# A change to a kernel

A Trainium2 kernel in raw Bass. Each change is traced through the code before it is run; then its result is given, and at the end why.

## The inputs

From the reference program:

~~~python
kernel_name = 'mk_early_fusion_d1_tok_img768_r4_a2e494'
~~~

The reference program's inputs, by name, type and shape:

~~~text
x: float32 [64, 1, 96, 96]
txt: float32 [64, 128, 192]
L0_tok_W: float32 [192, 256]
L0_attn_ln_g: float32 [192]
L0_attn_ln_b: float32 [192]
L0_attn_W_qkv: float32 [192, 576]
L0_attn_b_qkv: float32 [576]
L0_attn_qn_g: float32 [16]
L0_attn_qn_b: float32 [16]
L0_attn_kn_g: float32 [16]
L0_attn_kn_b: float32 [16]
L0_attn_W_proj: float32 [192, 192]
L0_attn_b_proj: float32 [192]
L0_ffn_gumbel_weights: float32 [3]
L0_ffn_n1l_g: float32 [192]
L0_ffn_n1l_b: float32 [192]
L0_ffn_n1s_g: float32 [192]
L0_ffn_n1s_b: float32 [192]
L0_ffn_w_qkv: float32 [192, 576]
L0_ffn_w_proj: float32 [192, 192]
L0_ffn_b_proj: float32 [192]
L0_ffn_n2l_g: float32 [192]
L0_ffn_n2l_b: float32 [192]
L0_ffn_n2s_g: float32 [192]
L0_ffn_n2s_b: float32 [192]
L0_ffn_w_fc1: float32 [192, 768]
L0_ffn_b_fc1: float32 [768]
L0_ffn_w_fc2: float32 [768, 192]
L0_ffn_b_fc2: float32 [192]
~~~

## The kernel

This version passes the check below. Parts that the changes do not touch are left out, as marked.

~~~python
from contextlib import ExitStack
import concourse.bass as bass
from concourse import mybir
F32 = mybir.dt.float32
F16 = mybir.dt.float16
ALU = mybir.AluOpType
ACT = mybir.ActivationFunctionType
AX_X = mybir.AxisListType.X
BATCH = 64
IMG = 36
TXT = 128
SEQ = IMG + TXT
D = 192
H = 12
HD = D // H
# ... lines 16 to 18 left out
PAIRS = BATCH // 2
LARGE = PAIRS // 2
KEEP = (D, D // 2, D // 3)
P = 128
C = 3
# ... lines 24 to 26 left out
LO = D - P
BLK = 64
NPT = H // 2
HG = 3
NHG = H // HG
TILES = C * NHG
WS = 64.0
# ... lines 34 to 38 left out
def at(n, per, k):
    if isinstance(n, int):
        return n * per + k
    j, off = n
    return j * (2 * per) + (off * per + k)
def later(n, k):
    return not isinstance(n, int) or n >= k
def build(nc, a):
    ctx = ExitStack()
    with ctx:
        def sb(name, shape, dt=F32):
            return ctx.enter_context(nc.sbuf_tensor(name, shape, dt))
        def sem(name):
            return ctx.enter_context(nc.semaphore(name))
        def sems(name):
            return [sem(f"{name}{i}") for i in range(2)]
        h1_dram = nc.dram_tensor("h1_scratch", [PAIRS, P, C * D], F32, kind="Internal").ap()
        x2_dram = nc.dram_tensor("x2_scratch", [PAIRS, P, C * D], F32, kind="Internal").ap()
        bank = [ctx.enter_context(nc.psum_tensor(f"bank{i}", [P, 512], F32)) for i in range(8)]
        SM = [bank[0], bank[1]]
# ... lines 59 to 64 stand in the diff
            return half(TP[b])[:, 0:NPT * SEQ].rearrange("p (t s) -> p t s", t=NPT)
        idf = sb("idf", [P, P])
        idh = sb("idh", [P, P], F16)
        ones = sb("ones", [P, P])
        neghalf = sb("neghalf", [P, 72])
        tokw = sb("tokw", [P, 2, D])
        w_qkv = {k: sb(f"w_qkv_{k}", [P, 4, 3 * D], F16) for k in ("A", "L", "S")}
        w_prj = {k: sb(f"w_prj_{k}", [P, 4, D], F16) for k in ("A", "L", "S")}
        w_fc1 = {k: sb(f"w_fc1_{k}", [P, 4, HID], F16) for k in ("L", "S")}
        w_fc2 = [sb(f"w_fc2_{i}", [P, NHT, k]) for i, k in enumerate((D,) + KEEP)]
        b_qkv = {k: sb(f"b_qkv_{k}", [P, 3 * D]) for k in ("A", "L", "S")}
        b_prj = {k: sb(f"b_prj_{k}", [P, D]) for k in ("A", "L", "S")}
# ... lines 77 to 83 left out
        hin = [sb(f"hin{i}", [P, C, D]) for i in range(2)]
# ... lines 85 to 89 left out
        xn = sb("xn", [P, C, D])
        xs = sb("xs", [P, C, 3 * P], F16)
        xt = sb("xt", [P, C, 3, P], F16)
        resx = [sb(f"resx{i}", [P, C, D]) for i in range(2)]
        resb = [sb(f"resb{i}", [P, C, D]) for i in range(2)]
        qk = sb("qk", [P, 2, C, D])
# ... lines 96 to 101 stand in the diff
        kT = sb("kT", [P, NPT, 2 * SEQ], F16)
        v1 = [sb(f"v1_{i}", [P, C, H, 32]) for i in range(2)]
        negmax = sb("negmax", [P, C, H])
        probs = sb("probs", [P, C, H, SEQ])
        oT = sb("oT", [P, 3, C, P])
        rden = sb("rden", [P, C, H])
        on = sb("on", [P, C, D])
        os_ = sb("os_", [P, C, 3 * P], F16)
        ou = sb("ou", [P, C, 3, P], F16)
# ... lines 111 to 132 left out
        s_tokin, s_hin = sems("tokens_loaded"), sems("h1_loaded")
        s_tokmm, s_toksb = sem("tok_multiplied"), sem("tok_copied")
        s_stats, s_aggr, s_ve, s_rstd = sem("stats"), sem("aggr"), sem("var_eps"), sem("rstd")
        s_xn, s_resx, s_resb = sem("xn_ready"), sem("resx_ready"), sem("resb_ready")
# ... lines 137 to 142 stand in the diff
        s_sc, s_mx = sem("scores_for_max"), sem("max_taken")
        s_mh, s_ml = sem("max_hi"), sem("max_lo")
        s_qmpe, s_qm = sem("shifted_q_transposed"), sem("shifted_qT_ready")
        s_st, s_ex = sem("scores_for_exp"), sem("exp_done")
        s_otpe, s_ot = sem("pv_multiplied"), sem("oT_copied")
        s_onpe, s_rden, s_on = sem("o_transposed"), sem("denominators"), sem("o_normed")
        s_ohi, s_olo, s_oupe, s_ou = sem("o_hi"), sem("o_lo"), sem("ou_transposed"), sem("ou_ready")
        s_ype, s_y = sem("proj_multiplied"), sem("attention_added")
        s_stored = sems("attention_stored")
        s_mx2, s_mh1 = sems("mlp_x2_loaded"), sems("mlp_h1_loaded")
        m_stats, m_aggr, m_ve, m_rstd = sem("m_stats"), sem("m_aggr"), sem("m_var_eps"), sem("m_rstd")
        m_xn, m_hi, m_lo, m_tpe, m_t = sem("m_xn"), sem("m_hi"), sem("m_lo"), sem("m_transposed"), sem("mT_ready")
        m_r1, m_res = sem("m_res_half"), sem("m_res")
# ... lines 156 to 182 stand in the diff
            base = 0 if k == "A" else PAIRS
            return n - base if isinstance(n, int) else n[0] * 2 + (n[1] - base)
        def run_mlp(eng, mstep):
# ... lines 186 to 195 left out
        def at_parity(n, per):
            return per * (n // 2 + 1) if isinstance(n, int) else n[0] * per + per * (n[1] // 2 + 1)
# ... lines 198 to 208 left out
        def _(sp):
# ... lines 210 to 233 left out
            for i, (g, b) in enumerate((("attn_qn_g", "attn_qn_b"), ("attn_kn_g", "attn_kn_b"))):
                load(tmpw[:, 1, 32 * i:32 * i + HD], a[g].partition_broadcast(P))
                load(tmpw[:, 1, 32 * i + HD:32 * i + 2 * HD], a[b].partition_broadcast(P))
            def index(p):
# ... lines 238 to 243 stand in the diff
                    sp.dma_start(hin[u][:, 0:2, :], txt).then_inc(s_tokin[u], 16)
# ... lines 245 to 268 stand in the diff
                p = index(m if isinstance(m, int) else m[0] * 2 + m[1])
                for dst, src, s in ((x2in, x2_dram, s_mx2), (h1in, h1_dram, s_mh1)):
                    sp.dma_start(dst[u][:, :, :].rearrange("p c d -> p (c d)"),
# ... lines 272 to 289 left out
        def _(pool):
# ... lines 291 to 308 left out
            pool.wait_ge(s_idm, 3)
            nc.gpsimd.memset(ks[:, :, 2 * HD:2 * HD + 2], 1.0)
            for t in v1:
# ... lines 312 to 346 stand in the diff
            def mres(m, u, k):
                for s in (s_mx2, s_mh1):
                    pool.wait_ge(s[u], at_parity(m, 16))
# ... lines 350 to 357 left out
            def mstep(m, u, kb, kf):
                if kf:
                    mfront(plus(m, 1), 1 - u)
                mres(m, u, kb)
            mfront(0, 0)
# ... lines 363 to 389 stand in the diff
                    act.wait_ge(s_qk, at(n, C, C))
                if later(n, 1):
                    act.wait_ge(s_ktpe, at(plus(n, -1), 2, 2))
                src = qk[:, 1, :, :].rearrange("p c (h d) -> p (c h) d", h=H).unsqueeze(2)
                nc.scalar.activation(ks[:, :, 0:2 * HD].rearrange("p g (r d) -> p g r d", r=2),
                                     src.to_broadcast([P, C * H, 2, HD]), ACT.Copy).then_inc(s_khi, 1)
                if later(n, 1):
                    act.wait_ge(s_qmpe, at(plus(n, -1), 2, 2))
                src = qk[:, 0, :, :].rearrange("p c (h d) -> p (c h) d", h=H).unsqueeze(2)
# ... lines 399 to 459 stand in the diff
                    act.wait_ge(m_tpe, at(plus(m, -1), 2, 2))
                nc.scalar.activation(xs[:, :, 0:D], xn[:, :, :], ACT.Copy).then_inc(m_hi, 1)
# ... lines 462 to 478 left out
        def _(dve):
# ... lines 480 to 554 left out
            def norm_stats(n, h, s_st, s_ag, s_v, lanes):
# ... lines 556 to 562 left out
                for lane, (mul, add) in enumerate(lanes):
                    V.tensor_scalar(ve[:, lane, :], mv[:, :, 1], mul, add, ALU.mult, ALU.add).then_inc(s_v, 1)
            def lows(n, src, dst, s_hi, s_lo):
                dve.wait_ge(s_hi, at(n, 1, 1))
                V.tensor_tensor(dst[:, :, D:2 * P], src[:, :, P:D], dst[:, :, P:D],
# ... lines 568 to 580 stand in the diff
                for c in range(C):
# ... lines 582 to 625 stand in the diff
                V.tensor_tensor(qk[:, :, :, :], qk[:, :, :, :],
                                gains[:, :, :].unsqueeze(2).to_broadcast([P, 2, C, D]),
                                ALU.mult).then_inc(s_qkg, 1)
                dve.wait_ge(s_qkg, at(n, 1, 1))
# ... lines 630 to 636 stand in the diff
                                ALU.subtract).then_inc(s_klo, 1)
                dve.wait_ge(s_qhi, at(n, 1, 1))
                V.scalar_tensor_tensor(out=qs[:, :, HD:2 * HD],
# ... lines 640 to 650 stand in the diff
                    rows = P if c < 2 else IMG_END
                    dve.wait_ge(s_sc, at(n, TILES, t + 1))
                    V.tensor_reduce(out=negmax[0:rows, c, heads_of(g)],
                                    in_=SM[t % 2][0:rows, 0:HG * SEQ].rearrange("p (h s) -> p h s", h=HG),
                                    op=ALU.max, axis=AX_X, negate=True).then_inc(s_mx, 1)
            def shift(n):
                dve.wait_ge(s_mx, at(n, TILES, TILES))
                nm = negmax[:, :, :].rearrange("p c h -> p (c h)")
# ... lines 659 to 727 stand in the diff
                dve.wait_ge(m_rstd, at(m, 1, 1))
                if later(m, 1):
# ... lines 730 to 759 left out
        def _(pe):
# ... lines 761 to 782 left out
            def split_product(out, lhs, w, cols):
                for i, (t, slot) in enumerate(((0, 0), (0, 1), (2, 0), (1, 2), (1, 3))):
                    last = mm(out, lhs[:, t, :], w[:, slot, cols], start=i == 0, stop=i == 4)
                return last
# ... lines 787 to 794 left out
            def transposes_heads(src, s_inc, before):
                for b in range(2):
                    before(b)
                    r = IMG_AT[b]
                    for t in range(NPT):
                        tr(half(TP[b])[:, t * SEQ:t * SEQ + TXT],
                           src[:, H * b + 2 * t:H * b + 2 * t + 2, :].rearrange("p a k -> p (a k)"), idh[:, :])
                    for t in range(NPT):
                        last = tr(half(TP[b])[:, t * SEQ + TXT:(t + 1) * SEQ],
# ... lines 804 to 862 stand in the diff
                        r = BLK * (h % 2)
                        cols = slice(i * SEQ, (i + 1) * SEQ)
                        for b in ((c,) if c < 2 else (0, 1)):
# ... lines 866 to 868 left out
                                m = IMG_END
                            q = 0 if c < 2 else IMG_AT[b]
# ... lines 871 to 958 stand in the diff
                def before(i):
                    if later(m, 1):
                        pe.wait_ge(m_t, at(plus(m, -1), 2, 2))
# ... lines 962 to 1042 left out
~~~

## The check

Each version is built for the chip and then run in the instruction-level simulator with its race detector on. The run must end, and the outputs must be finite and agree with the reference within bounds. A version can fail by a data race, a semaphore race, a deadlock, NaN or inf, wrong values, a read of memory that it has not written, or a refusal by the build. The simulator fills memory that was never written with NaN and refuses most reads of bytes that still belong to an earlier tile.

## Change 1, to the kernel above

~~~diff
--- before.py
+++ after.py
@@ -59,6 +59,10 @@
         SE = [bank[2], bank[3]]
         TP = [bank[4], bank[5]]
         G0, G1 = bank[6], bank[7]
+        QK_BANK = (G0, G1, G0)
+        V_BANK = ((G1, 0), (G1, D), (G0, 0))
+        O_BANK = (SE[0], SE[1], SE[0])
+        Y_BANK = ((SE[1], 0), (SE[1], D), (SE[0], 0))
         def half(b):
             return b[:, :].bitcast(F16)
         def item(b):
@@ -96,6 +100,7 @@
         sq = sb("sq", [P, 2, C, D])
         hvar = sb("hvar", [P, 72])
         hrstd = sb("hrstd", [P, 72])
+        newton = sb("newton", [P, 72])
         qs = sb("qs", [P, C * H, BLK], F16)
         ks = sb("ks", [P, C * H, BLK], F16)
         qT = sb("qT", [P, NPT, 2 * SEQ], F16)
@@ -137,6 +142,7 @@
         s_xhi, s_xlo, s_xtpe, s_xt = sem("x_hi"), sem("x_lo"), sem("x_transposed"), sem("xT_ready")
         s_qkmm, s_qk, s_vmm, s_v = sem("qk_multiplied"), sem("qk_copied"), sem("v_multiplied"), sem("v_copied")
         s_sq, s_hvar, s_hve, s_hrstd = sem("qk_squared"), sem("head_var"), sem("head_var_eps"), sem("head_rstd")
+        s_hln, s_newton = sem("head_log"), sem("head_rstd_refined")
         s_qkn, s_qkg, s_qkb = sem("qk_normed"), sem("qk_gained"), sem("qk_shifted")
         s_qhi, s_khi, s_qlo, s_klo, s_mz = sem("q_hi"), sem("k_hi"), sem("q_lo"), sem("k_lo"), sem("shift_cleared")
         s_ktpe, s_kt, s_qtpe, s_qt = sem("k_transposed"), sem("kT_ready"), sem("q_transposed"), sem("qT_ready")
@@ -156,27 +162,27 @@
         m_f1, m_g, m_f2, m_y = sem("fc1_multiplied"), sem("gelu_done"), sem("fc2_multiplied"), sem("mlp_added")
         s_out = sems("output_stored")
         block = ctx.enter_context(nc.Block())
+        UNITS = 2 * PAIRS
         def kind(n):
+            if not 0 <= n < UNITS:
+                return None
             return "A" if n < PAIRS else "L" if n < PAIRS + LARGE else "S"
-        def run_steps(eng, front, step):
-            front(0, 0, "A")
-            n = 0
-            last = 2 * PAIRS - 1
-            while n <= last:
+        def run_steps(eng, step):
+            n = -2
+            while n <= UNITS:
+                kinds = [kind(n + i) for i in (-1, 0, 1, 2)]
                 end = n
-                while end < last and kind(end + 1) == kind(n):
+                while [kind(end + i) for i in (-1, 0, 1, 2)] == kinds:
                     end += 1
-                for _ in range(2 if n == 0 else 0):
-                    step(n, n % 2, kind(n), kind(n + 1))
+                pairs = (end - n) // 2
+                if n < 2 or n % 2 or pairs < 2:
+                    step(n, n % 2, *kinds)
                     n += 1
-                pairs = (end - n) // 2
-                with eng.Fori(n // 2, n // 2 + pairs) as j:
-                    for u in range(2):
-                        step((j, u), u, kind(n), kind(n))
-                n += 2 * pairs
-                while n <= end:
-                    step(n, n % 2, kind(n), kind(n + 1) if n < last else None)
-                    n += 1
+                else:
+                    with eng.Fori(n // 2, n // 2 + pairs) as j:
+                        for u in range(2):
+                            step((j, u), u, *kinds)
+                    n += 2 * pairs
         def plus(n, k):
             return n + k if isinstance(n, int) else (n[0], n[1] + k)
         def pair_of(n, k):
@@ -238,6 +244,9 @@
                 return p if isinstance(p, int) else sp.snap(p)
             def load_unit(n, u, k):
                 p = index(pair_of(n, k))
+                if later(n, 2):
+                    sp.wait_ge(s_xn, at(plus(n, -2), C, C))
+                    sp.wait_ge(s_resb, at(plus(n, -2), 1, 1))
                 if k == "A":
                     txt = a["txt"].rearrange("(q b) t d -> q t b d", b=2)[bass.ds(p, 1), :, :, :]\
                         .rearrange("q t b d -> t (q b) d")
@@ -245,24 +254,25 @@
                     xp = a["patches"][bass.ds(p, 1), :, :, :].rearrange("o p t n -> p (o t) n")
                     sp.dma_start(patches[u][:, :, :], xp).then_inc(s_tokin[u], 16)
                 else:
-                    sp.wait_ge(s_stored[u], stored_count(n, u))
+                    sp.wait_ge(s_stored[u], stored_count(n))
                     src = h1_dram[bass.ds(p, 1), :, :].rearrange("o p f -> p (o f)")
                     sp.dma_start(hin[u][:, :, :].rearrange("p c d -> p (c d)"), src).then_inc(s_hin[u], 16)
-            def stored_count(n, u):
+            def stored_count(n):
                 return 16 * (n // 2 + 1 - PAIRS // 2) if isinstance(n, int) else \
                     n[0] * 16 + 16 * (n[1] // 2 + 1 - PAIRS // 2)
-            def front(n, u, k):
-                load_unit(n, u, k)
-            def step(n, u, kb, kf):
-                if kf:
-                    load_unit(plus(n, 1), 1 - u, kf)
-                p = index(pair_of(n, kb))
-                sp.wait_ge(s_y, at(n, 3, 3))
-                dst = h1_dram if kb == "A" else x2_dram
+            def store_unit(n, u, k):
+                p = index(pair_of(n, k))
+                sp.wait_ge(s_y, at(n, C, C))
+                dst = h1_dram if k == "A" else x2_dram
                 sp.dma_start(dst[bass.ds(p, 1), :, :].rearrange("o p f -> p (o f)"),
                              outb[u][:, :, :].rearrange("p c d -> p (c d)")).then_inc(s_stored[u], 16)
+            def step(n, u, ko, kb, kf, kp):
+                if kp:
+                    load_unit(plus(n, 2), u, kp)
+                if ko:
+                    store_unit(plus(n, -1), 1 - u, ko)
             sp.wait_ge(s_zero, 1)
-            run_steps(sp, front, step)
+            run_steps(sp, step)
             for u in range(2):
                 sp.wait_ge(s_stored[u], 16 * PAIRS)
             def mload(m, u):
@@ -312,35 +322,35 @@
                 last = nc.gpsimd.memset(t[:, :, :, HD:HD + 1], 1.0)
             last.then_inc(s_zero, 1)
             pool.wait_ge(s_zero, 1)
-            def front(n, u, k):
+            def power(n):
                 pool.wait_ge(s_ve, at(n, 2, 2))
                 nc.gpsimd.tensor_tensor(rstd[:, :, :], ve[:, :, :],
                                         neghalf[:, 0:2 * C].rearrange("p (a c) -> p a c", a=2),
                                         ALU.pow).then_inc(s_rstd, 1)
+            def residual(n, u, k):
                 if k == "A":
+                    pool.wait_ge(s_tokin[u], at_parity(n, 32))
                     pool.wait_ge(s_toksb, at(n, 1, 1))
-                    pool.wait_ge(s_tokin[u], at_parity(n, 32))
-                    base = hin[u]
                 else:
                     pool.wait_ge(s_resx, resx_count(n))
-                    base = resx[u]
                 if later(n, 2):
-                    pool.wait_ge(s_y, at(plus(n, -2), 3, 3))
-                nc.gpsimd.tensor_tensor(resb[u][:, :, :], base[:, :, :],
+                    pool.wait_ge(s_y, at(plus(n, -2), C, C))
+                nc.gpsimd.tensor_tensor(resb[u][:, :, :], (hin if k == "A" else resx)[u][:, :, :],
                                         b_prj[k][:, :].unsqueeze(1).to_broadcast([P, C, D]),
                                         ALU.add).then_inc(s_resb, 1)
-                if k == "A":
-                    pool.wait_ge(s_hve, at(n, 1, 1))
-                    nc.gpsimd.tensor_tensor(hrstd[:, :], hvar[:, :], neghalf[:, :], ALU.pow).then_inc(s_hrstd, 1)
+            def clear_shift(n):
                 if later(n, 1):
                     pool.wait_ge(s_qmpe, at(plus(n, -1), 2, 2))
                 zero = zeros[:, 0:1].unsqueeze(2).to_broadcast([P, C * H, 2])
                 nc.gpsimd.tensor_tensor(qs[:, :, 2 * HD:2 * HD + 2], zero, zero, ALU.add).then_inc(s_mz, 1)
-            def step(n, u, kb, kf):
-                if kf:
-                    front(plus(n, 1), 1 - u, kf)
+            def step(n, u, ko, kb, kf, kp):
+                if kf:
+                    residual(plus(n, 1), 1 - u, kf)
+                    clear_shift(plus(n, 1))
+                if kp:
+                    power(plus(n, 2))
             pool.wait_ge(s_wv, SETUP_STEPS)
-            run_steps(pool, front, step)
+            run_steps(pool, step)
             def mfront(m, u):
                 pool.wait_ge(m_ve, at(m, 1, 1))
                 nc.gpsimd.tensor_tensor(rstd[:, 0, :], ve[:, 0, :], neghalf[:, 0:C], ALU.pow).then_inc(m_rstd, 1)
@@ -363,27 +373,37 @@
             run_mlp(pool, mstep)
         @block.scalar
         def _(act):
-            def front_tok(n, u, k):
+            def tok_copy(n, u, k):
                 if k != "A":
                     return
                 act.wait_ge(s_tokmm, at(n, 1, 1))
                 if later(n, 2):
-                    act.wait_ge(s_y, at(plus(n, -2), 3, 3))
+                    act.wait_ge(s_xn, at(plus(n, -2), C, C))
+                    act.wait_ge(s_resb, at(plus(n, -2), 1, 1))
                 nc.scalar.activation(hin[u][0:IMG_END, 2, :], G1[0:IMG_END, 0:D], ACT.Copy).then_inc(s_toksb, 1)
-            def front_x(n, u, k):
+            def x_high(n):
                 act.wait_ge(s_xn, at(n, C, C))
                 if later(n, 1):
                     act.wait_ge(s_xtpe, at(plus(n, -1), 2, 2))
                 nc.scalar.activation(xs[:, :, 0:D], xn[:, :, :], ACT.Copy).then_inc(s_xhi, 1)
-                act.wait_ge(s_xtpe, at(n, 2, 2))
-                nc.scalar.activation(xt[:, 2, :, :].rearrange("p t n -> p (t n)"), half(TP[1])[:, 0:3 * P],
-                                     ACT.Copy).then_inc(s_xt, 1)
-            def front_sq(n, u, k):
+            def rows_copy(n, dst, s_pe, s_done, i):
+                c0, cn = ((0, 2), (2, 1))[i]
+                act.wait_ge(s_pe, at(n, 2, i + 1))
+                nc.scalar.activation(dst[:, c0:c0 + cn, :, :].rearrange("p c t n -> p (c t n)"),
+                                     half(TP[i])[:, 0:3 * cn * P], ACT.Copy).then_inc(s_done, 1)
+            def qk_square(n, k):
                 if k != "A":
                     return
                 act.wait_ge(s_qk, at(n, C, C))
                 nc.scalar.activation(sq[:, :, :, :], qk[:, :, :, :], ACT.Square).then_inc(s_sq, 1)
-            def front_hi(n, u, k):
+            def head_power(n, k):
+                if k != "A":
+                    return
+                act.wait_ge(s_hve, at(n, 1, 1))
+                nc.scalar.activation(hrstd[:, :], hvar[:, :], ACT.Ln).then_inc(s_hln, 1)
+                act.wait_ge(s_hln, at(n, 1, 1))
+                nc.scalar.activation(hrstd[:, :], hrstd[:, :], ACT.Exp, scale=-0.5).then_inc(s_hrstd, 1)
+            def qk_high(n, k):
                 if k == "A":
                     act.wait_ge(s_qkb, at(n, 1, 1))
                 else:
@@ -399,61 +419,65 @@
                 dst = qs[:, :, :].rearrange("p g (r d) -> p g r d", d=HD)[:, :, 0:4:3, :]
                 nc.scalar.activation(dst, src.to_broadcast([P, C * H, 2, HD]), ACT.Copy,
                                      scale=SCALE).then_inc(s_qhi, 1)
-            def front_t(n, u, k):
-                act.wait_ge(s_ktpe, at(n, 2, 2))
-                nc.scalar.activation(kT[:, :, SEQ:2 * SEQ], item(1), ACT.Copy).then_inc(s_kt, 1)
-                act.wait_ge(s_qtpe, at(n, 2, 2))
-                nc.scalar.activation(qT[:, :, SEQ:2 * SEQ], item(1), ACT.Copy).then_inc(s_qt, 1)
-            def exps(n):
-                act.wait_ge(s_qmpe, at(n, 2, 2))
-                nc.scalar.activation(qT[:, :, SEQ:2 * SEQ], item(1), ACT.Copy).then_inc(s_qm, 1)
-                for t in range(TILES):
+            def heads_copy(n, dst, s_pe, s_done):
+                act.wait_ge(s_pe, at(n, 2, 2))
+                nc.scalar.activation(dst[:, :, SEQ:2 * SEQ], item(1), ACT.Copy).then_inc(s_done, 1)
+            def exps(n, tiles):
+                for t in tiles:
                     c, g = divmod(t, NHG)
                     rows = P if c < 2 else IMG_END
                     act.wait_ge(s_st, at(n, TILES, t + 1))
-                    if t == 0:
-                        if later(n, 1):
-                            act.wait_ge(s_otpe, at(plus(n, -1), 2, 2))
+                    if t == 0 and later(n, 1):
+                        act.wait_ge(s_otpe, at(plus(n, -1), 2, 2))
                     nc.scalar.activation(probs[0:rows, c, heads_of(g), :],
                                          SE[t % 2][0:rows, 0:HG * SEQ].rearrange("p (h s) -> p h s", h=HG),
                                          ACT.Exp).then_inc(s_ex, 1)
-            def outs(n):
-                for b, bk in enumerate((G1, G0)):
+            def o_copy(n):
+                for b in range(2):
                     act.wait_ge(s_otpe, at(n, 2, b + 1))
-                    if b == 0:
-                        if later(n, 1):
-                            act.wait_ge(s_onpe, at(plus(n, -1), 3, 3))
-                    o = bk[:, 0:3 * SEQ].rearrange("p (g s) -> p g s", g=3)
+                    if b == 0 and later(n, 1):
+                        act.wait_ge(s_onpe, at(plus(n, -1), C, C))
+                    o = SM[b][:, 0:3 * SEQ].rearrange("p (g s) -> p g s", g=3)
                     nc.scalar.activation(oT[:, :, b, :], o[:, :, 0:TXT], ACT.Copy).then_inc(s_ot, 1)
                     nc.scalar.activation(oT[:, :, 2, IMG_AT[b]:IMG_AT[b] + IMG], o[:, :, TXT:SEQ],
                                          ACT.Copy).then_inc(s_ot, 1)
-                act.wait_ge(s_on, at(n, 3, 3))
+            def o_high(n):
+                act.wait_ge(s_on, at(n, C, C))
                 if later(n, 1):
                     act.wait_ge(s_oupe, at(plus(n, -1), 2, 2))
                 nc.scalar.activation(os_[:, :, 0:D], on[:, :, :], ACT.Copy).then_inc(s_ohi, 1)
-                act.wait_ge(s_oupe, at(n, 2, 2))
-                nc.scalar.activation(ou[:, 2, :, :].rearrange("p t n -> p (t n)"), half(TP[1])[:, 0:3 * P],
-                                     ACT.Copy).then_inc(s_ou, 1)
-            def front(n, u, k):
-                front_tok(n, u, k)
-                front_x(n, u, k)
-                front_sq(n, u, k)
-                front_hi(n, u, k)
-                front_t(n, u, k)
-            def step(n, u, kb, kf):
-                nx, v = plus(n, 1), 1 - u
-                if kf:
-                    front_tok(nx, v, kf)
-                    front_x(nx, v, kf)
-                    front_sq(nx, v, kf)
-                exps(n)
-                if kf:
-                    front_hi(nx, v, kf)
-                outs(n)
-                if kf:
-                    front_t(nx, v, kf)
+            def step(n, u, ko, kb, kf, kp):
+                prev, nx, n2 = plus(n, -1), plus(n, 1), plus(n, 2)
+                if kf:
+                    rows_copy(nx, xt, s_xtpe, s_xt, 0)
+                    rows_copy(nx, xt, s_xtpe, s_xt, 1)
+                if ko:
+                    o_high(prev)
+                    rows_copy(prev, ou, s_oupe, s_ou, 0)
+                    rows_copy(prev, ou, s_oupe, s_ou, 1)
+                if kf:
+                    qk_square(nx, kf)
+                if kb:
+                    heads_copy(n, qT, s_qmpe, s_qm)
+                    exps(n, range(0, 4))
+                if kf:
+                    head_power(nx, kf)
+                if kb:
+                    exps(n, range(4, TILES))
+                if kf:
+                    qk_high(nx, kf)
+                if kp:
+                    tok_copy(n2, u, kp)
+                if kb:
+                    o_copy(n)
+                if kf:
+                    heads_copy(nx, kT, s_ktpe, s_kt)
+                if kp:
+                    x_high(n2)
+                if kf:
+                    heads_copy(nx, qT, s_qtpe, s_qt)
             act.wait_ge(s_wv, SETUP_STEPS)
-            run_steps(act, front, step)
+            run_steps(act, step)
             def mfront(m, u):
                 act.wait_ge(m_xn, at(m, C, C))
                 if later(m, 1):
@@ -568,13 +592,14 @@
                                 ALU.subtract).then_inc(s_lo, 1)
                 V.tensor_tensor(dst[:, :, 2 * P:3 * P], src[:, :, 0:P], dst[:, :, 0:P],
                                 ALU.subtract).then_inc(s_lo, 1)
-            def front_x(n, u, k):
+            def x_stats(n, u, k):
                 if k == "A":
                     dve.wait_ge(s_tokin[u], at_parity(n, 32))
                     dve.wait_ge(s_toksb, at(n, 1, 1))
                 else:
                     dve.wait_ge(s_hin[u], hin_count(n))
                 norm_stats(n, hin[u], s_stats, s_aggr, s_ve, ((1.0 + EPS, EPS * EPS), (1.0, EPS)))
+            def x_norm(n, u, k):
                 dve.wait_ge(s_rstd, at(n, 1, 1))
                 if later(n, 1):
                     dve.wait_ge(s_xhi, at(plus(n, -1), 1, 1))
@@ -582,44 +607,51 @@
                     V.tensor_scalar(xn[:, c, :], hin[u][:, c, :], mv[:, c, 0:1], rstd[:, 0, c:c + 1],
                                     ALU.subtract, ALU.mult).then_inc(s_xn, 1)
                 if k != "A":
+                    dve.wait_ge(s_resb, at(plus(n, -2), 1, 1))
                     for c in range(C):
                         V.tensor_scalar(resx[u][:, c, :], hin[u][:, c, :], mv[:, c, 0:1], rstd[:, 1, c:c + 1],
                                         ALU.subtract, ALU.mult).then_inc(s_resx, 1)
                 dve.wait_ge(s_xn, at(n, C, C))
-                lows(n, xn, xs, s_xhi, s_xlo)
-                dve.wait_ge(s_xtpe, at(n, 2, 1))
-                V.tensor_copy(xt[:, 0:2, :, :].rearrange("p c t n -> p (c t n)"),
-                              half(TP[0])[:, 0:6 * P]).then_inc(s_xt, 1)
-            def front_qk(n, u, k, c):
+            def qk_copy(n, k, c):
                 dve.wait_ge(s_qkmm, at(n, C, c + 1))
-                if c == 0:
-                    if later(n, 1):
-                        dve.wait_ge(s_qhi, at(plus(n, -1), 1, 1))
+                if c == 0 and later(n, 1):
+                    dve.wait_ge(s_qhi, at(plus(n, -1), 1, 1))
                 V.scalar_tensor_tensor(out=qk[:, :, c, :],
-                                       in0=G0[:, 0:2 * D].rearrange("p (a d) -> p a d", a=2), scalar=1.0 / WS,
+                                       in0=QK_BANK[c][:, 0:2 * D].rearrange("p (a d) -> p a d", a=2),
+                                       scalar=1.0 / WS,
                                        in1=b_qkv[k][:, 0:2 * D].rearrange("p (a d) -> p a d", a=2),
                                        op0=ALU.mult, op1=ALU.add).then_inc(s_qk, 1)
-            def front_v(n, u, k):
-                for c in range(C):
+            def v_copy(n, u, k, chunks):
+                for c in chunks:
+                    bk, o = V_BANK[c]
                     dve.wait_ge(s_vmm, at(n, 2, 1 if c < 2 else 2))
-                    o = 0 if c != 1 else D
-                    if c == 0:
-                        if later(n, 2):
-                            dve.wait_ge(s_otpe, at(plus(n, -2), 2, 2))
+                    if c == 0 and later(n, 2):
+                        dve.wait_ge(s_otpe, at(plus(n, -2), 2, 2))
                     V.scalar_tensor_tensor(out=v1[u][:, c, :, 0:HD],
-                                           in0=G1[:, o:o + D].rearrange("p (h d) -> p h d", h=H), scalar=1.0 / WS,
+                                           in0=bk[:, o:o + D].rearrange("p (h d) -> p h d", h=H), scalar=1.0 / WS,
                                            in1=b_qkv[k][:, 2 * D:3 * D].rearrange("p (h d) -> p h d", h=H),
                                            op0=ALU.mult, op1=ALU.add).then_inc(s_v, 1)
-            def front_norm(n, u, k):
+            def head_variance(n, k):
                 if k != "A":
                     return
-                heads = qk[:, :, :, :].rearrange("p a c (h d) -> p (a c h) d", h=H)
                 dve.wait_ge(s_sq, at(n, 1, 1))
                 V.tensor_reduce(out=hvar[:, :], in_=sq[:, :, :, :].rearrange("p a c (h d) -> p (a c h) d", h=H),
                                 op=ALU.add, axis=AX_X).then_inc(s_hvar, 1)
                 dve.wait_ge(s_hvar, at(n, 1, 1))
                 V.tensor_scalar(hvar[:, :], hvar[:, :], 1.0 / HD, EPS, ALU.mult, ALU.add).then_inc(s_hve, 1)
+            def head_norm(n, k):
+                if k != "A":
+                    return
+                heads = qk[:, :, :, :].rearrange("p a c (h d) -> p (a c h) d", h=H)
                 dve.wait_ge(s_hrstd, at(n, 1, 1))
+                V.scalar_tensor_tensor(out=newton[:, :], in0=hrstd[:, :], scalar=-0.5, in1=hrstd[:, :],
+                                       op0=ALU.mult, op1=ALU.mult).then_inc(s_newton, 1)
+                dve.wait_ge(s_newton, at(n, 3, 1))
+                V.tensor_tensor(newton[:, :], newton[:, :], hvar[:, :], ALU.mult).then_inc(s_newton, 1)
+                dve.wait_ge(s_newton, at(n, 3, 2))
+                V.scalar_tensor_tensor(out=hrstd[:, :], in0=newton[:, :], scalar=1.5, in1=hrstd[:, :],
+                                       op0=ALU.add, op1=ALU.mult).then_inc(s_newton, 1)
+                dve.wait_ge(s_newton, at(n, 3, 3))
                 V.tensor_tensor(heads, heads, hrstd[:, :].unsqueeze(2).to_broadcast([P, 72, HD]),
                                 ALU.mult).then_inc(s_qkn, 1)
                 dve.wait_ge(s_qkn, at(n, 1, 1))
@@ -630,7 +662,7 @@
                 V.tensor_tensor(qk[:, :, :, :], qk[:, :, :, :],
                                 shifts[:, :, :].unsqueeze(2).to_broadcast([P, 2, C, D]),
                                 ALU.add).then_inc(s_qkb, 1)
-            def front_lo(n, u, k):
+            def qk_low(n):
                 dve.wait_ge(s_khi, at(n, 1, 1))
                 V.tensor_tensor(ks[:, :, 3 * HD:4 * HD],
                                 qk[:, 1, :, :].rearrange("p c (h d) -> p (c h) d", h=H), ks[:, :, 0:HD],
@@ -640,11 +672,9 @@
                                        in0=qk[:, 0, :, :].rearrange("p c (h d) -> p (c h) d", h=H),
                                        scalar=SCALE, in1=qs[:, :, 0:HD], op0=ALU.mult,
                                        op1=ALU.subtract).then_inc(s_qlo, 1)
-            def front_t(n, u, k):
-                dve.wait_ge(s_ktpe, at(n, 2, 1))
-                V.tensor_copy(kT[:, :, 0:SEQ], item(0)).then_inc(s_kt, 1)
-                dve.wait_ge(s_qtpe, at(n, 2, 1))
-                V.tensor_copy(qT[:, :, 0:SEQ], item(0)).then_inc(s_qt, 1)
+            def heads_copy(n, dst, s_pe, s_done):
+                dve.wait_ge(s_pe, at(n, 2, 1))
+                V.tensor_copy(dst[:, :, 0:SEQ], item(0)).then_inc(s_done, 1)
             def maxes(n, tiles):
                 for t in tiles:
                     c, g = divmod(t, NHG)
@@ -659,69 +689,79 @@
                 V.tensor_copy(qs[:, :, 2 * HD], nm).then_inc(s_mh, 1)
                 dve.wait_ge(s_mh, at(n, 1, 1))
                 V.tensor_tensor(qs[:, :, 2 * HD + 1], nm, qs[:, :, 2 * HD], ALU.subtract).then_inc(s_ml, 1)
-                dve.wait_ge(s_qmpe, at(n, 2, 1))
-                V.tensor_copy(qT[:, :, 0:SEQ], item(0)).then_inc(s_qm, 1)
-            def outs(n, u):
-                for c in range(C):
-                    bk = (G1, G0)[c % 2]
-                    o = bk[:, 0:3 * P].rearrange("p (h e) -> p h e", h=H)
-                    dve.wait_ge(s_onpe, at(n, C, c + 1))
-                    V.reciprocal(rden[:, c, :], o[:, :, HD]).then_inc(s_rden, 1)
-                    dve.wait_ge(s_rden, at(n, C, c + 1))
-                    if c == 0:
-                        if later(n, 1):
-                            dve.wait_ge(s_ohi, at(plus(n, -1), 1, 1))
-                    V.tensor_tensor(on[:, c, :].rearrange("p (h d) -> p h d", h=H), o[:, :, 0:HD],
-                                    rden[:, c, :].unsqueeze(2).to_broadcast([P, H, HD]),
-                                    ALU.mult).then_inc(s_on, 1)
-                dve.wait_ge(s_on, at(n, C, C))
-                lows(n, on, os_, s_ohi, s_olo)
-                dve.wait_ge(s_oupe, at(n, 2, 1))
-                V.tensor_copy(ou[:, 0:2, :, :].rearrange("p c t n -> p (c t n)"),
-                              half(TP[0])[:, 0:6 * P]).then_inc(s_ou, 1)
+            def o_norm(n, c):
+                o = O_BANK[c][:, 0:3 * P].rearrange("p (h e) -> p h e", h=H)
+                dve.wait_ge(s_onpe, at(n, C, c + 1))
+                V.reciprocal(rden[:, c, :], o[:, :, HD]).then_inc(s_rden, 1)
+                dve.wait_ge(s_rden, at(n, C, c + 1))
+                if c == 0 and later(n, 1):
+                    dve.wait_ge(s_ohi, at(plus(n, -1), 1, 1))
+                V.tensor_tensor(on[:, c, :].rearrange("p (h d) -> p h d", h=H), o[:, :, 0:HD],
+                                rden[:, c, :].unsqueeze(2).to_broadcast([P, H, HD]),
+                                ALU.mult).then_inc(s_on, 1)
             def adds(n, u):
                 dve.wait_ge(s_resb, at(n, 1, 1))
                 if later(n, 2):
                     dve.wait_ge(s_stored[u], at_parity(plus(n, -2), 16))
                 for c in range(C):
-                    bk, o = ((G0, 0), (G0, D), (G1, 0))[c]
+                    bk, o = Y_BANK[c]
                     dve.wait_ge(s_ype, at(n, 2, 1 if c < 2 else 2))
                     V.scalar_tensor_tensor(out=outb[u][:, c, :], in0=bk[:, o:o + D], scalar=1.0 / WS,
                                            in1=resb[u][:, c, :], op0=ALU.mult, op1=ALU.add).then_inc(s_y, 1)
-            def front(n, u, k):
-                front_x(n, u, k)
-                for c in range(C):
-                    front_qk(n, u, k, c)
-                front_v(n, u, k)
-                front_norm(n, u, k)
-                front_lo(n, u, k)
-                front_t(n, u, k)
-            def step(n, u, kb, kf):
-                nx, v = plus(n, 1), 1 - u
-                maxes(n, range(0, 2))
-                if kf:
-                    front_x(nx, v, kf)
-                maxes(n, range(2, 6))
-                if kf:
-                    front_qk(nx, v, kf, 0)
-                maxes(n, range(6, 8))
-                if kf:
-                    front_qk(nx, v, kf, 1)
-                maxes(n, range(8, 10))
-                if kf:
-                    front_qk(nx, v, kf, 2)
-                maxes(n, range(10, 12))
-                shift(n)
-                if kf:
-                    front_v(nx, v, kf)
-                    front_norm(nx, v, kf)
-                    front_lo(nx, v, kf)
-                outs(n, u)
-                adds(n, u)
-                if kf:
-                    front_t(nx, v, kf)
+            def step(n, u, ko, kb, kf, kp):
+                prev, nx, n2, v = plus(n, -1), plus(n, 1), plus(n, 2), 1 - u
+                if kb:
+                    maxes(n, (0, 1))
+                if ko:
+                    o_norm(prev, 0)
+                    o_norm(prev, 1)
+                if kb:
+                    maxes(n, (2, 3))
+                if ko:
+                    o_norm(prev, 2)
+                if kf:
+                    qk_copy(nx, kf, 0)
+                if kb:
+                    maxes(n, (4, 5))
+                if ko:
+                    dve.wait_ge(s_on, at(prev, C, C))
+                    lows(prev, on, os_, s_ohi, s_olo)
+                if kf:
+                    qk_copy(nx, kf, 1)
+                if kb:
+                    maxes(n, (6, 7))
+                if kf:
+                    qk_copy(nx, kf, 2)
+                if kb:
+                    maxes(n, (8, 9))
+                if ko:
+                    adds(prev, v)
+                if kf:
+                    v_copy(nx, v, kf, (0, 1))
+                if kb:
+                    maxes(n, (10, 11))
+                    shift(n)
+                if kf:
+                    v_copy(nx, v, kf, (2,))
+                if kb:
+                    heads_copy(n, qT, s_qmpe, s_qm)
+                if kf:
+                    head_variance(nx, kf)
+                    head_norm(nx, kf)
+                if kp:
+                    x_stats(n2, u, kp)
+                if kf:
+                    qk_low(nx)
+                if kp:
+                    x_norm(n2, u, kp)
+                if kf:
+                    heads_copy(nx, kT, s_ktpe, s_kt)
+                if kp:
+                    lows(n2, xn, xs, s_xhi, s_xlo)
+                if kf:
+                    heads_copy(nx, qT, s_qtpe, s_qt)
             dve.wait_ge(s_zero, 1)
-            run_steps(dve, front, step)
+            run_steps(dve, step)
             def mfront(m, u):
                 dve.wait_ge(s_mx2[u], at_parity(m, 16))
                 norm_stats(m, x2in[u], m_stats, m_aggr, m_ve, ((1.0, EPS),))
@@ -804,59 +844,57 @@
                                   src[r:r + IMG, 2 * H + 2 * t:2 * H + 2 * t + 2, :]
                                   .rearrange("p a k -> p (a k)"), idh[r:r + IMG, r:r + IMG])
                     last.then_inc(s_inc, 1)
-            def front_tok(n, u, k):
+            def tok(n, u, k):
                 if k != "A":
                     return
                 pe.wait_ge(s_tokin[u], at_parity(n, 32))
-                if later(n, 2):
-                    pe.wait_ge(s_y, at(plus(n, -2), 3, 3))
                 if later(n, 1):
-                    pe.wait_ge(s_v, at(plus(n, -1), 3, 3))
+                    pe.wait_ge(s_v, at(plus(n, -1), C, 2))
                 for t in range(2):
                     last = mm(G1[0:IMG_END, 0:D], patches[u][:, t, :], tokw[:, t, :], start=t == 0, stop=t == 1)
                 last.then_inc(s_tokmm, 1)
-            def front_x(n, u, k):
+            def x_transposes(n):
                 pe.wait_ge(s_xlo, at(n, 2, 2))
                 def before(i):
                     if later(n, 1):
                         pe.wait_ge(s_qt, at(plus(n, -1), 2, 2))
                 transposes_rows(xs, s_xtpe, before)
-            def front_qk(n, u, k, c):
-                pe.wait_ge(s_xt, at(n, 2, 2))
+            def qk_product(n, k, c):
                 if c == 0:
-                    if later(n, 2):
-                        pe.wait_ge(s_y, at(plus(n, -2), 3, 2))
-                if later(n, 1) or c:
-                    pe.wait_ge(s_qk, at(n, C, c))
-                split_product(G0[:, 0:2 * D], xt[:, c, :, :], w_qkv[k], slice(0, 2 * D)).then_inc(s_qkmm, 1)
-            def front_v(n, u, k):
-                if k == "A":
+                    pe.wait_ge(s_xt, at(n, 2, 2))
+                    if later(n, 1):
+                        pe.wait_ge(s_v, at(plus(n, -1), C, C))
+                elif c == 1 and k == "A":
                     pe.wait_ge(s_toksb, at(n, 1, 1))
-                if later(n, 2):
-                    pe.wait_ge(s_y, at(plus(n, -2), 3, 3))
-                for c in range(C):
-                    if c == 2:
-                        pe.wait_ge(s_v, at(n, C, 2))
-                    o = 0 if c != 1 else D
-                    last = split_product(G1[:, o:o + D], xt[:, c, :, :], w_qkv[k], slice(2 * D, 3 * D))
-                    if c:
-                        last.then_inc(s_vmm, 1)
-            def front_t(n, u, k):
+                elif c == 2:
+                    pe.wait_ge(s_qk, at(n, C, 1))
+                split_product(QK_BANK[c][:, 0:2 * D], xt[:, c, :, :], w_qkv[k],
+                              slice(0, 2 * D)).then_inc(s_qkmm, 1)
+            def v_product(n, k, chunks):
+                pe.wait_ge(s_qk, at(n, C, 2 if chunks[0] == 0 else 3))
+                for c in chunks:
+                    bk, o = V_BANK[c]
+                    last = split_product(bk[:, o:o + D], xt[:, c, :, :], w_qkv[k], slice(2 * D, 3 * D))
+                last.then_inc(s_vmm, 1)
+            def k_transposes(n):
                 pe.wait_ge(s_klo, at(n, 1, 1))
-                def before_k(i):
+                def before(b):
                     if later(n, 1):
-                        pe.wait_ge(s_ou, at(plus(n, -1), 2, 2))
-                transposes_heads(ks, s_ktpe, before_k)
+                        pe.wait_ge(s_qm, at(plus(n, -1), 2, 2))
+                    else:
+                        pe.wait_ge(s_xt, at(n, 2, 2))
+                transposes_heads(ks, s_ktpe, before)
+            def q_transposes(n):
                 pe.wait_ge(s_qlo, at(n, 1, 1))
                 pe.wait_ge(s_mz, at(n, 1, 1))
-                def before_q(i):
-                    pe.wait_ge(s_kt, at(n, 2, 2))
-                transposes_heads(qs, s_qtpe, before_q)
+                def before(b):
+                    pe.wait_ge(s_kt, at(n, 2, b + 1))
+                transposes_heads(qs, s_qtpe, before)
             def scores(n, tiles, bank_of, keys_out, s_free, s_done):
                 lhs, rhs = (kT, qT) if keys_out else (qT, kT)
                 for t in tiles:
                     c, g = divmod(t, NHG)
-                    if later(n, 1) or t >= 2:
+                    if t >= 2:
                         pe.wait_ge(s_free, at(n, TILES, t - 1))
                     for i in range(HG):
                         h = heads_of(g).start + 2 * i
@@ -871,88 +909,111 @@
                             last = mm(bank_of[t % 2][q:q + m, cols], lhs[r:r + BLK, h // 2, o:o + m],
                                       rhs[r:r + BLK, h // 2, SEQ * b:SEQ * (b + 1)], start=True, stop=True)
                     last.then_inc(s_done, 1)
-            def shift(n, kf):
+            def max_scores(n, tiles):
+                if tiles[0] == 0:
+                    pe.wait_ge(s_kt, at(n, 2, 2))
+                    pe.wait_ge(s_qt, at(n, 2, 2))
+                    if later(n, 1):
+                        pe.wait_ge(s_ot, at(plus(n, -1), 4, 4))
+                scores(n, tiles, SM, False, s_mx, s_sc)
+            def exp_scores(n):
+                if later(n, 1):
+                    pe.wait_ge(s_y, at(plus(n, -1), C, C))
+                pe.wait_ge(s_qm, at(n, 2, 2))
+                scores(n, range(TILES), SE, True, s_ex, s_st)
+            def shift(n, ko, kf):
                 pe.wait_ge(s_ml, at(n, 1, 1))
                 def before(b):
-                    if kf:
+                    if ko:
+                        pe.wait_ge(s_ou, at(plus(n, -1), 2, 2))
+                    else:
                         pe.wait_ge(s_xt, at(plus(n, 1), 2, 2))
                 transposes_heads(qs, s_qmpe, before)
-                pe.wait_ge(s_qm, at(n, 2, 2))
-            def pv(n, u, kf):
+            def pv(n, u):
                 pe.wait_ge(s_ex, at(n, TILES, TILES))
-                for b, bk in enumerate((G1, G0)):
-                    if kf and b == 0:
-                        pe.wait_ge(s_v, at(plus(n, 1), C, C))
-                    elif kf:
-                        pe.wait_ge(s_qk, at(plus(n, 1), C, C))
+                pe.wait_ge(s_v, at(n, C, C))
+                for b in range(2):
                     for g in range(3):
                         o = slice(g * SEQ, (g + 1) * SEQ)
                         for h in range(4 * g, 4 * g + 4):
                             q = 32 * (h % 4)
-                            mm(bk[q:q + 32, o], v1[u][:, b, h, :], probs[:, b, h, :], start=True, stop=False,
+                            mm(SM[b][q:q + 32, o], v1[u][:, b, h, :], probs[:, b, h, :], start=True, stop=False,
                                tile_position=(0, q))
                         r = IMG_AT[b]
                         for h in range(4 * g, 4 * g + 4):
                             q = 32 * (h % 4)
-                            last = mm(bk[q:q + 32, o], v1[u][r:r + IMG, 2, h, :], probs[r:r + IMG, 2, h, :],
+                            last = mm(SM[b][q:q + 32, o], v1[u][r:r + IMG, 2, h, :], probs[r:r + IMG, 2, h, :],
                                       start=False, stop=True, tile_position=(r, q))
                     last.then_inc(s_otpe, 1)
-            def outs(n, k):
-                for c in range(C):
-                    bk = (G1, G0)[c % 2]
+            def o_transposes(n, c):
+                if c == 0:
                     pe.wait_ge(s_ot, at(n, 4, 4))
-                    if c == 2:
-                        pe.wait_ge(s_on, at(n, C, 1))
-                    for g in range(3):
-                        last = tr(bk[:, g * P:(g + 1) * P], oT[:, g, c, :], idf[:, :])
-                    last.then_inc(s_onpe, 1)
+                elif c == 2:
+                    pe.wait_ge(s_on, at(n, C, 1))
+                for g in range(3):
+                    last = tr(O_BANK[c][:, g * P:(g + 1) * P], oT[:, g, c, :], idf[:, :])
+                last.then_inc(s_onpe, 1)
+            def ou_transposes(n, kf):
                 pe.wait_ge(s_olo, at(n, 2, 2))
                 def before(i):
-                    pe.wait_ge(s_qm, at(n, 2, 2))
+                    if kf:
+                        pe.wait_ge(s_xt, at(plus(n, 2), 2, 2))
                 transposes_rows(os_, s_oupe, before)
+            def proj(n, k):
                 pe.wait_ge(s_ou, at(n, 2, 2))
+                pe.wait_ge(s_on, at(n, C, C))
                 for c in range(C):
-                    bk, o = ((G0, 0), (G0, D), (G1, 0))[c]
-                    if c == 0 or c == 2:
-                        pe.wait_ge(s_on, at(n, C, 3))
+                    bk, o = Y_BANK[c]
                     last = split_product(bk[:, o:o + D], ou[:, c, :, :], w_prj[k], slice(0, D))
                     if c:
                         last.then_inc(s_ype, 1)
-            def front(n, u, k):
-                front_tok(n, u, k)
-                front_x(n, u, k)
-                for c in range(C):
-                    front_qk(n, u, k, c)
-                front_v(n, u, k)
-                front_t(n, u, k)
-            def step(n, u, kb, kf):
-                nx, v = plus(n, 1), 1 - u
-                pe.wait_ge(s_kt, at(n, 2, 2))
-                pe.wait_ge(s_qt, at(n, 2, 2))
-                scores(n, range(0, 4), SM, False, s_mx, s_sc)
-                if kf:
-                    front_tok(nx, v, kf)
-                    front_x(nx, v, kf)
-                scores(n, range(4, 8), SM, False, s_mx, s_sc)
-                if kf:
-                    front_qk(nx, v, kf, 0)
-                scores(n, range(8, 10), SM, False, s_mx, s_sc)
-                if kf:
-                    front_qk(nx, v, kf, 1)
-                scores(n, range(10, 12), SM, False, s_mx, s_sc)
-                if kf:
-                    front_qk(nx, v, kf, 2)
-                shift(n, kf)
-                scores(n, range(0, 6), SE, True, s_ex, s_st)
-                if kf:
-                    front_v(nx, v, kf)
-                scores(n, range(6, 12), SE, True, s_ex, s_st)
-                pv(n, u, kf)
-                outs(n, kb)
-                if kf:
-                    front_t(nx, v, kf)
+            def step(n, u, ko, kb, kf, kp):
+                prev, nx, n2 = plus(n, -1), plus(n, 1), plus(n, 2)
+                if kf:
+                    x_transposes(nx)
+                if kb:
+                    max_scores(n, (0, 1))
+                if ko:
+                    o_transposes(prev, 0)
+                    o_transposes(prev, 1)
+                if kb:
+                    max_scores(n, (2, 3))
+                if kf:
+                    qk_product(nx, kf, 0)
+                if ko:
+                    o_transposes(prev, 2)
+                if kb:
+                    max_scores(n, (4, 5))
+                if kf:
+                    qk_product(nx, kf, 1)
+                if kb:
+                    max_scores(n, (6, 7))
+                if ko:
+                    ou_transposes(prev, kf)
+                if kf:
+                    qk_product(nx, kf, 2)
+                if kb:
+                    max_scores(n, (8, 9))
+                if ko:
+                    proj(prev, ko)
+                if kf:
+                    v_product(nx, kf, (0, 1))
+                if kb:
+                    max_scores(n, (10, 11))
+                if kf:
+                    v_product(nx, kf, (2,))
+                if kb:
+                    shift(n, ko, kf)
+                    exp_scores(n)
+                if kp:
+                    tok(n2, u, kp)
+                if kb:
+                    pv(n, u)
+                if kf:
+                    k_transposes(nx)
+                    q_transposes(nx)
             pe.wait_ge(s_zero, 1)
-            run_steps(pe, front, step)
+            run_steps(pe, step)
             yacc = (bank[3], G0, G1)
             def mT_transposes(m):
                 pe.wait_ge(m_lo, at(m, 2, 2))
~~~

### Trace

1. Hunks in diff order.
 - Bank tables: `QK_BANK` and `V_BANK` on G0/G1, `O_BANK` and `Y_BANK` on SE; pv moves to SM.
 - New SBUF `newton` [P,72]; new semaphores `s_hln`, `s_newton`.
 - `run_steps` runs n from -2 to 64 with four kinds (n-1, n, n+1, n+2).
 - SP: `load_unit` moves two units ahead, the store one unit behind.
 - Pool: `power`, `residual` and `clear_shift`; the head power leaves Pool.
 - ACT: row copies for both TP banks, Ln/Exp for the head rstd, new order.
 - DVE: Newton refinement, split front, `o_norm` and `adds` for n-1.
 - PE: new order and new bank waits, among them `q_transposes` with `s_kt` at `b + 1`.

2. Loop. n=-2 gives [None,None,None,A], n=-1 [None,None,A,A], n=0 [None,A,A,A], n=1 AAAA with n<2, a plain step. At n=2 `end` is 30, so pairs=14 and j runs 1..14. Then 30, 31, 32, 33 are plain, 34..45 a loop of 6 pairs, 46..49 plain, 50..61 a loop, and 62, 63, 64 plain. Each unit meets kp, kf, kb and ko once. For (j,-1), `at_parity` gives per*j, the count for unit 2j-1. The indexing closes.

3. SP. Is `hin[u]` reloaded too soon? `sp.wait_ge(s_xn, at(plus(n, -2), C, C))` and the `s_resb` wait cover it; for L/S, resb follows `s_resx`, so the resx reads are covered too. Patches are read by tok, which precedes xn. h1 for unit 32 waits for `s_stored[0]` >= 16, the store of unit 0. The stores total 32 per parity, matching `16 * PAIRS`. Closed.

4. Pool and x path. rstd(n+2) needs ve(n+2), which DVE raises after x_norm(n+1). `x_norm` overwrites `resx[u]` after `s_resb` of n-2. xn is overwritten after xhi(n-1), and after the DVE `lows` reads of n-1: `x_norm` waits for `s_rstd` of n, which Pool raises after its wait for `s_ve` of n, and DVE raises that behind those reads. xs is overwritten after xtpe(n-1), and `lows` waits for xhi. Clearing qs columns 32:34 waits for qmpe(n-1). hin_count and resx_count are left out; the printed lines show no fault in their use.

5. G banks. tok(n+2) writes G1 after `s_v` of n+1 reaches 2, so both G1 V chunks are read. For unit 1 that is 2. QK chunk 0 in G0 waits for all three V copies of the previous unit; chunk 1 in G1 waits for toksb on A; chunk 2 in G0 waits for `s_qk` 1. V chunks 0 and 1 wait for 2, V chunk 2 waits for 3. `s_v` and `s_qk` are raised by DVE alone, in order, so their partial counts name definite copies. Closed.

6. SM and SE. Max scores for n wait for `s_ot` of n-1 at 4. pv waits for all exps, and the shift before it needed all maxes. O transposes in SE follow the exps; chunk 2 waits for `s_on` 1. proj waits for `s_on` 3. exp scores wait for `s_y` of n-1. These banks close. V offsets 0 and D in one bank form complete, sequential groups, so the second first_mm clears only bits already finished with.

7. Head rstd. Ln of hvar is safe in form because hve adds EPS to a mean of squares; Exp with scale -0.5 gives the inverse root. Newton forms -0.5*r*r, times hvar, then (+1.5)*r, each with its `s_newton` wait at 1, 2, 3. That is r*(1.5 - 0.5*v*r^2), correct. The next Ln into hrstd waits for hve(n), after the DVE reads of n-1.

8. Cycle check at a middle n. PE needs mx 5 and 6 for tiles 6 and 7, and DVE takes maxes 4 and 5 before it waits for ohi. ohi needs `s_on` 3, which DVE raises before `lows`. PE qk2 comes before max 8,9, as in DVE. ACT `head_power` follows exps 0..3, fed by PE exp scores that wait only for y and qm. DVE waits for toksb(n+2) in `x_stats`; PE tok follows exp scores and ACT `tok_copy` follows `qk_high`, whose qkb is already raised. No cycle appears. At n=64, `ou_transposes` has no xt wait, but exp_scores(63) already waited for qm(63).

9. TP banks. Xt, ou, shifted q, k and q use TP in turn. x_transposes waits for `s_qt` 2 of the previous unit, ou for xt 2, shift for ou 2 (unit 0: xt(1) at 2), k for `s_qm` 2 (unit 0: xt(0) at 2). Both xt increments now come from ACT. All are full counts.

10. The remaining TP handover is `pe.wait_ge(s_kt, at(n, 2, b + 1))`. Who raises `s_kt`? DVE does, by `V.tensor_copy(dst[:, :, 0:SEQ], item(0)).then_inc(s_done, 1)`, reading TP[0]. ACT does also, by `nc.scalar.activation(dst[:, :, SEQ:2 * SEQ], item(1), ACT.Copy).then_inc(s_done, 1)`, reading TP[1]. Unit 0, step -1: before(0) waits for `s_kt` >= 1. Either increment satisfies this, yet only the DVE one frees TP[0]. The removed line waited for `at(n, 2, 2)`.

11. Does another wait order the two? DVE waits for `s_ktpe` 1 and ACT for `s_ktpe` 2, but DVE has `qk_low(nx)`, then `x_norm(n2)`, before its kT copy. `x_norm` waits for Pool's rstd and runs three chunks. ACT in step -1 has no `o_copy`, so it may reach its copy and finish it first. Neither copy waits for the other. PE's other waits are `s_qlo` and `s_mz`: qlo precedes `x_norm`, and mz is Pool's. Neither shows that DVE has read TP[0]. The Trainium skill's overview says the engines are independent and meet only through semaphores, so ktpe order does not order the two increments.

12. Consequence: if ACT's increment arrives first, PE writes TP[0] with q transposes while DVE may still copy k from it. That is a PSUM bank race too, and could put q into kT. If DVE arrives first, the run has right values, yet the wait still has two possible sources. before(1) waits for 2 and is sound. The same ambiguity recurs at each unit, with `s_kt` >= 2n+1.

13. Remaining buffers. kT is overwritten after exp_scores(n) on PE; qT likewise after its readers. probs waits for otpe(n-1), v1 for otpe(n-2), oT for onpe(n-1). sq is rewritten after `s_qk` of the new unit, which DVE raises after its old reduce. No second fault appears.

14. Weighing. The ambiguous wait on `s_kt` exists on every schedule and first at unit 0; the overwrite of TP[0] depends on which engine finishes first. The forecast is a semaphore race at that wait, with the data race on TP[0] as its possible companion.

Verdict before the run: it fails with a semaphore race (chance of passing: 8 in 100).

### Result

The version failed with a semaphore race.

~~~text
SemaphoreRace: PE (I-5838) waits for semaphore $143 kT_ready >= 1, which can be met by DVE (I-3027) (incremented it to 1) and also by Activation (I-937) (incremented it to 2): on hardware the wait may pass after either.
~~~

## Trying a fix

Step 10 found it: PE's `kT_ready >= 1` is `before(0)` in `q_transposes` for unit 0, and DVE's increment to 1 or Activation's to 2 could meet it. The repair tried here counts both copies; the other printed waits on two-engine semaphores already do.

~~~diff
--- before.py
+++ after.py
@@ -889,5 +889,5 @@
                 pe.wait_ge(s_mz, at(n, 1, 1))
                 def before(b):
-                    pe.wait_ge(s_kt, at(n, 2, b + 1))
+                    pe.wait_ge(s_kt, at(n, 2, 2))
                 transposes_heads(qs, s_qtpe, before)
             def scores(n, tiles, bank_of, keys_out, s_free, s_done):
~~~

Count 2n+2 needs both kT copies, so neither engine's increment can stand in for the other and both TP banks are free. Both copies depend only on earlier k transposes and on work that does not await these q transposes, so no cycle is added. The remaining risk is a fault hidden by this early stop, such as a bank handover resting on left-out lines or the accuracy of the logarithmic head power. Chance of passing: 85 in 100.

The patched version passed the check.

The run confirms that the full count closes the race and leaves no deadlock or hidden fault that the check sees; the patched version was not run on a chip. The patch cures the fault. It gives up the overlap the change sought here: q transposes into TP[0] now also wait for ACT's copy out of TP[1]. Separate semaphores for the DVE and ACT copies in `heads_copy` could keep that overlap.

## Why change 1 failed

The rule is the one the message states: a wait that either of two unordered increments can meet may pass after either. Before the change, the full count protected both banks.

A run on a chip could go wrong. The Trainium skill's PSUM page says that TensorE writing a bank and quadrant while VectorE reads it raises `PSUM_COLLISION`, and that colliding reads mostly get wrong data. By the code, even a late read that does not overlap the write would put q into kT. That order was not run.

The trace in hindsight. The forecast before the run was right; steps 10 and 11 decided it, and both hold.

Step 8 is false in "PE exp scores that wait only for y and qm": `scores` also waits on `s_ex` from tile 2, for counts 1 and 2 at tiles 2 and 3. ACT raises these from the tiles before, so no cycle follows.

The message bears out steps 12 and 14: the wait fails the check also when DVE's increment arrives first. The trace named no second fault, and the patched version's pass bears that out as far as the check reaches, the left-out `hin_count` and `resx_count` of step 4 included.

To carry over. When a wait takes a partial count of a semaphore that two engines raise, check that each increment it does not count is ordered after the wait or after the increments it counts; otherwise the partial count does not tell which buffer is free.
